# A change to a kernel

A Trainium2 kernel in Tile for eight cores. Each change is traced through the code before it is run; then its result is given, and at the end why.

## The reference

~~~python
import numpy as np
import jax
import jax.numpy as jnp
def _softmax(x, axis=-1):
    return jax.nn.softmax(x, axis=axis)
def _gelu(x):
    return jax.nn.gelu(x, approximate=True)
def _silu(x):
    return jax.nn.silu(x)
def _sigmoid(x):
    return jax.nn.sigmoid(x)
def _layernorm(x, axis=-1, eps=1e-05):
    m = jnp.mean(x, axis=axis, keepdims=True)
    v = jnp.var(x, axis=axis, keepdims=True)
    return (x - m) / jnp.sqrt(v + eps)
def _scatter_add(tgt, idx, src, axis=0):
    return tgt.at[idx].add(src)
def _segment_sum(src, seg, n):
    return jax.ops.segment_sum(src, seg, n)
kernel_name = 'mk_adaln_ffn_d1_seqx_r8_f84b39'
def setup_float32(seed: int=0):
    np.random.seed(seed)
    _w = jnp.asarray
    def _rec_inputs():
        import jax
        import jax.numpy as jnp
        _rk = jax.random.key(0)
        x = -8.015e-05 + 0.9999 * jax.random.normal(jax.random.fold_in(_rk, 1), (16, 128, 256), jnp.float32)
        _lenS = 128 - jax.random.randint(jax.random.fold_in(_rk, 7), (16,), 0, max(1, 128 // 4) + 1, jnp.int32)
        _lenS2 = 128 - jax.random.randint(jax.random.fold_in(_rk, 8), (16,), 0, max(1, 128 // 4) + 1, jnp.int32)
        cond_1024 = 0.00191187 + 0.999416 * jax.random.normal(jax.random.fold_in(_rk, 11), (16, 128), jnp.float32)
        return (x, cond_1024)
    x, cond_1024 = _rec_inputs()
    def _L0_cond_setup():
        import jax, jax.numpy as jnp
        import numpy as np
        B, N, V_DIM, Q_DIM = (32, 100, 256, 128)
        key = jax.random.key(0)
        k1, k2, k3, k4 = jax.random.split(key, 4)
        v = jax.random.normal(k1, (B, N, V_DIM), dtype=jnp.float32)
        q = jax.random.normal(k2, (B, Q_DIM), dtype=jnp.float32)
        W3 = jax.random.normal(k3, (Q_DIM, V_DIM), dtype=jnp.float32) * (1.0 / np.sqrt(Q_DIM))
        b3 = jnp.zeros((V_DIM,), dtype=jnp.float32)
        W2 = jax.random.normal(k4, (V_DIM, V_DIM), dtype=jnp.float32) * (1.0 / np.sqrt(V_DIM))
        b2 = jnp.zeros((V_DIM,), dtype=jnp.float32)
        return {'v': v, 'q': q, 'W3': W3, 'b3': b3, 'W2': W2, 'b2': b2}
    _L0_cond_all = _L0_cond_setup()
    _L0_cond_in = {k: v for k, v in _L0_cond_all.items() if k in ('W3', 'b3', 'W2', 'b2')}
    del _L0_cond_all
    def _L0_ffn_setup():
        import jax, jax.numpy as jnp
        import numpy as np
        EPS = 1e-05
        def _act_quant(x):
            scale = 127.0 / jnp.clip(jnp.max(jnp.abs(x), axis=-1, keepdims=True), EPS)
            return jnp.clip(jnp.round(x * scale), -128.0, 127.0) / scale
        def _weight_quant(w):
            scale = 1.0 / jnp.clip(jnp.mean(jnp.abs(w)), EPS)
            return jnp.clip(jnp.round(w * scale), -1.0, 1.0) / scale
        def _bitlinear(x, w):
            xq = x + jax.lax.stop_gradient(_act_quant(x) - x)
            wq = w + jax.lax.stop_gradient(_weight_quant(w) - w)
            return jnp.einsum('bsd,hd->bsh', xq, wq)
        key = jax.random.key(0)
        k1, k2, k3 = jax.random.split(key, 3)
        B, S, D, H = (4, 512, 256, 1024)
        x = jax.random.normal(k1, (B, S, D), dtype=jnp.float32)
        w1 = jax.random.normal(k2, (H, D), dtype=jnp.float32) * (1.0 / np.sqrt(D))
        w2 = jax.random.normal(k3, (D, H), dtype=jnp.float32) * (1.0 / np.sqrt(H))
        return {'x': x, 'w1': w1, 'w2': w2}
    _L0_ffn_all = _L0_ffn_setup()
    _L0_ffn_in = {k: v for k, v in _L0_ffn_all.items() if k in ('w1', 'w2')}
    del _L0_ffn_all
    return {'x': x, 'cond_1024': cond_1024, 'L0_cond_W3': _L0_cond_in['W3'], 'L0_cond_b3': _L0_cond_in['b3'], 'L0_cond_W2': _L0_cond_in['W2'], 'L0_cond_b2': _L0_cond_in['b2'], 'L0_ffn_w1': _L0_ffn_in['w1'], 'L0_ffn_w2': _L0_ffn_in['w2']}
def reference_float32(x, cond_1024, L0_cond_W3, L0_cond_b3, L0_cond_W2, L0_cond_b2, L0_ffn_w1, L0_ffn_w2):
    import jax
    import jax.numpy as jnp
    def _L0_cond_ref(v, q, W3, b3, W2, b2):
        import jax, jax.numpy as jnp
        import numpy as np
        B, N, V_DIM, Q_DIM = (32, 100, 256, 128)
        q_emb = jax.nn.relu(q @ W3 + b3)
        n = v.shape[1]
        v_sum = jnp.sum(v, axis=1, keepdims=True)
        x = (n * v + v_sum) * q_emb[:, None, :]
        return jax.nn.relu(x @ W2 + b2)
    def _L0_ffn_ref(x, w1, w2):
        import jax, jax.numpy as jnp
        import numpy as np
        EPS = 1e-05
        def _act_quant(x):
            scale = 127.0 / jnp.clip(jnp.max(jnp.abs(x), axis=-1, keepdims=True), EPS)
            return jnp.clip(jnp.round(x * scale), -128.0, 127.0) / scale
        def _weight_quant(w):
            scale = 1.0 / jnp.clip(jnp.mean(jnp.abs(w)), EPS)
            return jnp.clip(jnp.round(w * scale), -1.0, 1.0) / scale
        def _bitlinear(x, w):
            xq = x + jax.lax.stop_gradient(_act_quant(x) - x)
            wq = w + jax.lax.stop_gradient(_weight_quant(w) - w)
            return jnp.einsum('bsd,hd->bsh', xq, wq)
        h = _bitlinear(x, w1)
        h = jax.nn.gelu(h)
        return _bitlinear(h, w2)
    x = x + _L0_ffn_ref(_L0_cond_ref(x, cond_1024, L0_cond_W3, L0_cond_b3, L0_cond_W2, L0_cond_b2), L0_ffn_w1, L0_ffn_w2)
    return x
_drawn_inputs = setup_float32
def setup_float32(seed=0):
    import zlib
    import numpy as np
    out = dict(_drawn_inputs(seed))
    spreads = {'L0_cond_b3': (0.0, 0.1), 'L0_cond_b2': (0.0, 0.1)}
    factors = {}
    for name, (base, spread) in spreads.items():
        noise = np.random.default_rng([zlib.crc32(name.encode()), seed]).standard_normal(out[name].shape)
        drawn = base * np.exp(spread * noise) if base else spread * noise
        out[name] = jnp.asarray(drawn.astype(out[name].dtype))
    for name, factor in factors.items():
        out[name] = (out[name] * factor).astype(out[name].dtype)
    return out
def setup_inputs():
    return {k: jnp.asarray(v).astype(jnp.bfloat16) for k, v in setup_float32(0).items()}
def reference(**inputs):
    out = reference_float32(**{k: v.astype(jnp.float32) for k, v in inputs.items()})
    return jax.tree.map(lambda v: v.astype(jnp.bfloat16), out)
~~~

## The kernel

This version passes the check below.

~~~python
from concourse import bass, mybir
from concourse.libnrt import PhysicalAddress, logical_to_physical_core_id
from concourse.replica_groups import get_dma_mask_from_physical
F32 = mybir.dt.float32
BF = mybir.dt.bfloat16
FP16 = mybir.dt.float16
I16 = mybir.dt.int16
ALU = mybir.AluOpType
ACT = mybir.ActivationFunctionType
AX = mybir.AxisListType
ENG = mybir.EngineType
EPS = 1e-5
GROUPS = [list(range(8))]
SHARD = ("core_a", "core_b", "hbm")
def input_shard_spec():
    return {
        "x": (SHARD, None, None),
        "cond_1024": (SHARD, None),
        "L0_ffn_w1": (SHARD, None),
        "L0_ffn_w2": (None, SHARD),
    }
def kernel(tc, ins, outs):
    nc = tc.nc
    x, cond = ins["x"], ins["cond_1024"]
    W3, b3, W2, b2 = ins["L0_cond_W3"], ins["L0_cond_b3"], ins["L0_cond_W2"], ins["L0_cond_b2"]
    w1, w2 = ins["L0_ffn_w1"], ins["L0_ffn_w2"]
    out = outs[0]
    V, S, G, T, P = nc.vector, nc.scalar, nc.gpsimd, nc.tensor, nc.sync
    with (
        tc.tile_pool(name="sb", bufs=1) as sb,
        tc.tile_pool(name="ps", bufs=1, space=bass.MemoryType.PSUM) as ps,
    ):
        def sbt(shape, dt, name):
            return sb.tile(shape, dt, name=name)
        def bank(shape, dt, name, n):
            return ps.tile(shape, dt, name=name, tag=f"b{n}", bufs=1)
        recv1 = sbt([128, 8], F32, "recv1")
        recv2 = sbt([128, 8], F32, "recv2")
        w1r = [sbt([128, 8, 128], BF, f"w1r{n}") for n in range(2)]
        w1T = [sbt([128, 8, 128], BF, f"w1T{n}") for n in range(2)]
        w2T = sbt([128, 8, 256], BF, "w2T")
        every = [sbt([128, 8, 256], BF, f"every{t}") for t in range(2)]
        ov = out[:, :, :].rearrange("(r t) p d -> t p r d", t=2)
        with (
            tc.manual_schedule(engines={ENG.PE, ENG.Activation, ENG.DVE, ENG.Pool, ENG.SP}),
            tc.collective(
                replica_groups=GROUPS,
                shared_outs=[recv1[:], recv2[:], w1r[0][:], w1r[1][:], w2T[:], every[0][:], every[1][:]],
                sems=8,
            ) as cc,
        ):
            s_m1, s_m2, s_a, s_b, s_w2, *s_o = cc.sems
            w1s = sbt([128, 256], BF, "w1s")
            w2s = sbt([128, 2, 128], BF, "w2s")
            xs = sbt([128, 2, 256], BF, "xs")
            w2c = sbt([128, 2, 256], BF, "w2c")
            w3 = sbt([128, 256], BF, "w3")
            cT = sbt([128, 2], BF, "cT")
            b3T = sbt([128, 2], BF, "b3T")
            ones = sbt([128, 128], BF, "ones")
            V.memset(ones[:], 1.0)
            b2r = sbt([128, 256], BF, "b2r")
            V.memset(b2r[:], 0.0)
            P.dma_start(out=w1s[:], in_=w1[:, :])
            P.dma_start(out=xs[:], in_=x[:, :, :].rearrange("t p d -> p t d"))
            P.dma_start(out=w3[:], in_=W3[:, :])
            P.dma_start(out=cT[:], in_=cond[:, :].rearrange("t p -> p t"))
            P.dma_start(out=b3T[:], in_=b3[:].rearrange("(k p) -> p k", p=128))
            P.dma_start(out=b2r[0:1, :], in_=b2[:].rearrange("(a b) -> a b", a=1))
            P.dma_start(out=w2s[:], in_=w2[:, :].rearrange("(i p) h -> p i h", p=128))
            S.preload_act_table(ACT.Gelu_apprx_tanh)
            ident = sbt([128, 128], BF, "ident")
            G.affine_select(out=ident[:], in_=ones[:], compare_op=ALU.is_equal, fill=0.0,
                            base=0, pattern=[[-1, 128]], channel_multiplier=1)
            G.dma_start(out=w2c[:], in_=W2[:, :].rearrange("(k p) d -> p k d", p=128))
            onesN = sbt([128, 128], F32, "onesN")
            V.memset(onesN[:], 1.0 / 262144.0)
            floor = sbt([128, 8], F32, "floor")
            V.memset(floor[:, 0:7], -1.0)
            V.memset(floor[:, 7:8], EPS)
            p128 = sbt([128, 1], F32, "p128")
            V.memset(p128[:], 128.0)
            frac = sbt([128, 2], F32, "frac")
            V.memset(frac[:, 0:1], 1.0)
            V.memset(frac[:, 1:2], 1.0 / 127.0)
            mm = sbt([128, 128], BF, "mm")
            V.tensor_scalar(mm[:], ident[:], 128.0, 1.0, ALU.mult, ALU.add)
            identh = sbt([128, 128], FP16, "identh")
            V.tensor_copy(identh[:], ident[:])
            dum = bank([128, 128], F32, "dum", 6)
            def bcast(dst, src, sem):
                cc.remote_dma_broadcast_einops(dst, src, remote_sem=sem, repeat="R p f -> S p R f")
            def warm(n):
                for _ in range(n):
                    T.matmul(dum[:, 0:128], lhsT=ones[:], rhs=ones[:], start=True, stop=True)
            acc1 = sbt([128, 1], F32, "acc1")
            acc2 = sbt([128, 1], F32, "acc2")
            V.tensor_reduce(acc1[:], w1s[:], AX.X, ALU.add, apply_absolute_value=True)
            cc.remote_dma_broadcast_einops(recv1[:].rearrange("p (r f) -> p r f", f=1), acc1[:], remote_sem=s_m1, repeat="R p f -> S p R f")
            cc.wait_inc(s_m1, 16, acquire=[recv1[:]])
            pw1 = [bank([128, 2, 64], BF, f"pw1{n}", 1 + n) for n in range(2)]
            px = [bank([128, 2, 128], F32, f"px{k}", 3 + k) for k in range(2)]
            pq = [bank([128, 2], F32, f"pq{k}", 5 + 2 * k) for k in range(2)]
            wo = [sbt([128, 2, 64], BF, f"wo{n}") for n in range(2)]
            warm(17)
            for n in range(2):
                for k in range(2):
                    T.transpose(pw1[n][:, k, :], w1s[n * 64:n * 64 + 64, k * 128:(k + 1) * 128],
                                ident[n * 64:n * 64 + 64, n * 64:n * 64 + 64])
                S.activation(wo[n][:], pw1[n][:], ACT.Copy)
            bcast(w1r[0][:], wo[0][:].rearrange("p k h -> p (k h)"), s_a)
            cc.wait_inc(s_a, 16, acquire=[w1r[0][:]])
            bcast(w1r[1][:], wo[1][:].rearrange("p k h -> p (k h)"), s_b)
            cc.wait_inc(s_b, 16, acquire=[w1r[1][:]])
            warm(3)
            for t in range(2):
                for k in range(2):
                    T.matmul(px[k][:, t, :], lhsT=xs[:, t, k * 128:(k + 1) * 128], rhs=mm[:], start=True, stop=True)
            for k in range(2):
                T.matmul(pq[k][:], lhsT=w3[:, k * 128:(k + 1) * 128], rhs=cT[:], start=True, stop=True)
            warm(5)
            qe = [sbt([128, 2], F32, f"qe{k}") for k in range(2)]
            V.tensor_scalar(qe[0][:], pq[0][:], b3T[:, 0:1], 0.0, ALU.add, ALU.max)
            S.activation(qe[1][:], pq[1][:], ACT.Relu, bias=b3T[:, 1:2])
            xq = sbt([128, 2, 2, 128], BF, "xq")
            for t in range(2):
                V.tensor_scalar(xq[:, t, 0, :], px[0][:, t, :], qe[0][:, t:t + 1], None, ALU.mult)
                S.activation(xq[:, t, 1, :], px[1][:, t, :], ACT.Copy, scale=qe[1][:, t:t + 1])
            py = [bank([128, 256], F32, f"py{t}", 6 * t) for t in range(2)]
            pw2 = bank([128, 256], BF, "pw2", 2)
            p1 = bank([128, 2, 8], F32, "p1", 7)
            m1 = [sbt([128, 1], F32, f"m1{t}") for t in range(2)]
            r1 = [sbt([128, 1], F32, f"r1{t}") for t in range(2)]
            sc1 = [sbt([128, 1], F32, f"sc1{t}") for t in range(2)]
            yb = [sbt([128, 256], BF, f"yb{t}") for t in range(2)]
            yqT = sbt([128, 2, 2, 128], BF, "yqT")
            junk = [sbt([128, 256], BF, f"junk{t}") for t in range(2)]
            pyT = [bank([128, 2, 128], BF, f"pyT{t}", 3 + t) for t in range(2)]
            th = [sbt([128, 8], F32, f"th{i}") for i in range(2)]
            mean1, mean2 = th[0][:, 7:8], th[1][:, 7:8]
            rw = [sbt([128, 1], F32, f"rw{i}") for i in range(2)]
            wi = [sbt([128, 8, 128], I16, f"wi{n}") for n in range(2)]
            absw2 = sbt([128, 256], BF, "absw2")
            w2r = sbt([128, 256], BF, "w2r")
            w2i = sbt([128, 256], I16, "w2i")
            w2p = sbt([128, 256], BF, "w2p")
            def ymm(t):
                T.matmul(py[t][:], lhsT=ones[:], rhs=b2r[:], start=True, stop=False)
                for k in range(2):
                    T.matmul(py[t][:], lhsT=xq[:, t, k, :], rhs=w2c[:, k, :], start=False, stop=(k == 1))
            def wmean(i, recv):
                T.matmul(p1[:, i, :], lhsT=onesN[:], rhs=recv[:], start=True, stop=True)
            def wscan(i):
                V.tensor_tensor_scan(th[i][:], p1[:, i, :], floor[:], 0.0, ALU.add, ALU.max)
            def wrec(i):
                V.reciprocal(rw[i][:], th[i][:, 7:8])
            def kh(w, k):
                return w[:, :, k * 64:(k + 1) * 64]
            def yred(t):
                V.tensor_scalar(junk[t][:], py[t][:], 1.0 / 127.0, EPS / 127.0, ALU.mult, ALU.max, accum_out=m1[t][:])
            def ytr(t):
                for k in range(2):
                    T.transpose(pyT[t][:, k, :], yb[t][:, k * 128:(k + 1) * 128], ident[:])
            def yev(t):
                V.tensor_scalar(yqT[:, t, :, :], pyT[t][:], 128.0, 128.0, ALU.max, ALU.subtract)
            def yact(t):
                S.activation(yb[t][:], py[t][:], ACT.Identity, scale=r1[t][:], bias=p128[:])
            T.matmul(py[0][:], lhsT=ones[:], rhs=b2r[:], start=True, stop=False)
            for k in range(2):
                T.matmul(py[0][:], lhsT=xq[:, 0, k, :], rhs=w2c[:, k, :], start=False, stop=(k == 1))
            wmean(0, recv1)
            ymm(1)
            S.activation(absw2[:], w2s[:].rearrange("p i h -> p (i h)"), ACT.Abs, accum_out=acc2[:])
            bcast(recv2[:].rearrange("p (r f) -> p r f", f=1), acc2[:], s_m2)
            cc.wait_inc(s_m2, 16, acquire=[recv2[:]])
            for i in range(2):
                T.transpose(pw2[:, i * 128:(i + 1) * 128], w2s[:, i, :], ident[:])
            dum = bank([128, 128], F32, "dum2", 5)
            warm(8)
            yred(0)
            wscan(0)
            V.reciprocal(r1[0][:], m1[0][:])
            wrec(0)
            yact(0)
            S.activation(w2r[:], pw2[:], ACT.Copy)
            ytr(0)
            wmean(1, recv2)
            V.tensor_scalar(wi[0][:], w1r[0][:], rw[0][:], 1.0, ALU.mult, ALU.min)
            yred(1)
            V.tensor_scalar(w1T[0][:], wi[0][:], 1.0, -1.0, ALU.min, ALU.max)
            G.tensor_scalar(sc1[0][:], m1[0][:], mean1, 1.0, ALU.mult, ALU.mult)
            G.tensor_scalar(kh(wi[1], 0), kh(w1r[1], 0), rw[0][:], 0.0, ALU.mult, ALU.add)
            S.activation(kh(wi[1], 1), kh(w1r[1], 1), ACT.Copy, scale=rw[0][:])
            yev(0)
            V.reciprocal(r1[1][:], m1[1][:])
            wscan(1)
            V.tensor_scalar(w1T[1][:], wi[1][:], 1.0, -1.0, ALU.min, ALU.max)
            wrec(1)
            yact(1)
            G.tensor_scalar(sc1[1][:], m1[1][:], mean1, 1.0, ALU.mult, ALU.mult)
            G.tensor_scalar(w2i[:], w2r[:], rw[1][:], 0.0, ALU.mult, ALU.add)
            g = [sbt([128, 8, 128], F32, f"g{t}") for t in range(2)]
            m2 = [sbt([128, 2], F32, f"m2{t}") for t in range(2)]
            s2 = [sbt([128, 2], F32, f"s2{t}") for t in range(2)]
            r2 = [sbt([128, 1], F32, f"r2{t}") for t in range(2)]
            sc2 = [sbt([128, 1], F32, f"sc2{t}") for t in range(2)]
            hq = [sbt([128, 8, 128], FP16, f"hq{t}") for t in range(2)]
            hqT = [sbt([128, 8, 128], BF, f"hqT{t}") for t in range(2)]
            phb = {(0, 0): 1, (0, 1): 5, (1, 0): 6, (1, 1): 7}
            ptb = [3, 4, 1, 5]
            pob = [2, 6]
            pT, po = {}, {}
            def ffn1(t, n):
                ph = bank([128, 8, 64], F32, f"ph{t}{n}", phb[t, n])
                for k in range(2):
                    T.matmul(ph[:], lhsT=yqT[:, t, k, :], rhs=w1T[n][:, :, k * 64:(k + 1) * 64], start=(k == 0), stop=(k == 1))
                S.activation(g[t][:, :, n * 64:(n + 1) * 64], ph[:], ACT.Gelu_apprx_tanh, scale=sc1[t][:])
            def hmax(t, n):
                V.tensor_reduce(m2[t][:, n:n + 1], g[t][:, :, n * 64:(n + 1) * 64], AX.XY, ALU.max, apply_absolute_value=True)
            def hscale(t):
                V.tensor_tensor_scan(s2[t][:], m2[t][:], frac[:], EPS, ALU.max, ALU.mult)
                V.reciprocal(r2[t][:], s2[t][:, 1:2])
            def oscale(t):
                V.tensor_scalar(sc2[t][:], s2[t][:, 1:2], mean2, None, ALU.mult)
            def quant(e, t, a, b):
                e.tensor_scalar(hq[t][:, a:b, :], g[t][:, a:b, :], r2[t][:], 1536.0, ALU.mult, ALU.add)
            def quant_s(t, a, b):
                S.activation(hq[t][:, a:b, :], g[t][:, a:b, :], ACT.Copy, scale=r2[t][:], bias=1536.0)
            def tr(t, a):
                pT[t, a] = bank([128, 2, 128], FP16, f"pT{t}{a}", ptb[a // 2])
                for c in range(a, a + 2):
                    T.transpose(pT[t, a][:, c - a, :], hq[t][:, c, :], identh[:])
            def ev(t, a):
                V.tensor_scalar(hqT[t][:, a:a + 2, :], pT[t, a][:], 1536.0, None, ALU.subtract)
            def ev_s(t, a):
                S.activation(hqT[t][:, a:a + 2, :], pT[t, a][:], ACT.Copy, bias=-1536.0)
            border = [[4, 5, 0, 1, 6, 7, 2, 3], [0, 1, 2, 3, 4, 5, 6, 7]]
            def mm2(t, a, b, h=None):
                n = slice(0, 256) if h is None else slice(h * 128, h * 128 + 128)
                if a == 0:
                    po[t, h] = bank([128, n.stop - n.start], F32, f"po{t}{h}", pob[t] + (h or 0))
                for i in range(a, b):
                    c = border[t][i]
                    T.matmul(po[t, h][:], lhsT=hqT[t][:, c, :], rhs=w2T[:, c, n], start=(i == 0), stop=(i == 7))
            def outp(t, h=None):
                n = slice(0, 256) if h is None else slice(h * 128, h * 128 + 128)
                V.scalar_tensor_tensor(every[t][:, 0, n], po[t, h][:], sc2[t][:], xs[:, t, n], ALU.mult, ALU.add)
            ffn1(0, 0)
            ytr(1)
            yev(1)
            V.tensor_scalar(w2p[:], w2i[:], 1.0, -1.0, ALU.min, ALU.max)
            bcast(w2T[:], w2p[:], s_w2)
            cc.wait_inc(s_w2, 16, acquire=[w2T[:]])
            ffn1(0, 1)
            ffn1(1, 0)
            ffn1(1, 1)
            hmax(0, 0)
            hmax(0, 1)
            hscale(0)
            quant_s(0, 4, 6)
            quant(G, 0, 0, 2)
            quant_s(0, 6, 8)
            quant(G, 0, 2, 4)
            dum = bank([128, 128], F32, "dum3", 0)
            warm(6)
            for a in (4, 0, 6, 2):
                tr(0, a)
            hmax(1, 0)
            hmax(1, 1)
            ev_s(0, 4)
            ev_s(0, 0)
            ev(0, 6)
            V.tensor_tensor_scan(s2[1][:], m2[1][:], frac[:], EPS, ALU.max, ALU.mult)
            ev(0, 2)
            V.reciprocal(r2[1][:], s2[1][:, 1:2])
            oscale(0)
            quant(V, 1, 0, 4)
            quant(G, 1, 4, 8)
            oscale(1)
            mm2(0, 0, 8)
            for a in (0, 2, 4, 6):
                tr(1, a)
            outp(0)
            ev_s(1, 0)
            ev(1, 2)
            ev_s(1, 4)
            ev(1, 6)
            mm2(1, 0, 2, 0)
            mm2(1, 0, 2, 1)
            mm2(1, 2, 4, 0)
            mm2(1, 2, 4, 1)
            mm2(1, 4, 6, 0)
            mm2(1, 6, 8, 0)
            outp(1, 0)
            mm2(1, 4, 6, 1)
            mm2(1, 6, 8, 1)
            outp(1, 1)
            for arm in tc.SwitchCoreId([ENG.Pool, ENG.SP]):
                rank = arm.logical % 8
                base = arm.logical - rank
                root = logical_to_physical_core_id(base, arm.node_id_4)
                pa = PhysicalAddress.from_phys(root, node_id=arm.node_id_4)
                masks = [0] + [
                    get_dma_mask_from_physical(logical_to_physical_core_id(base + r, arm.node_id_4), root)
                    for r in range(1, 8)]
                incs = [bin(m).count("1") for m in masks]
                near = [r for r in range(1, 8) if incs[r] == 16]
                far = [r for r in range(1, 8) if incs[r] != 16]
                cuts = [near[:2], far[:3], near[2:] + far[3:]]
                sems = [s_m1, s_m2, s_a] + s_o
                parts = [(t, sems[3 * t + i], rs) for t in range(2) for i, rs in enumerate(cuts)]
                def store(t, rs):
                    while rs:
                        n = 1
                        while n < len(rs) and rs[n] - rs[n - 1] == rs[1] - rs[0]:
                            n += 1
                        sl = slice(rs[0], rs[n - 1] + 1, rs[1] - rs[0] if n > 1 else 1)
                        P.dma_start(out=ov[t][:, sl, :], in_=every[t][:, sl, :])
                        rs = rs[n:]
                if rank == 0:
                    store(0, [0])
                    for i, (t, sem, rs) in enumerate(parts):
                        if i == 2:
                            store(1, [0])
                        cc.wait_inc(sem, (1 + t) * sum(incs[r] for r in rs), acquire=[every[t][:, r, :] for r in rs])
                        store(t, sorted(rs))
                else:
                    for t in range(2):
                        sem = [p[1] for p in parts if p[0] == t and rank in p[2]][0]
                        for h in range(1 + t):
                            n = slice(0, 256) if t == 0 else slice(h * 128, h * 128 + 128)
                            cc.remote_dma(every[t][:, rank, n], every[t][:, 0, n], remote_sem=sem,
                                          pid=pa.pnc, routing_id=pa.rid, dma_engine_mask=masks[rank])
~~~

## The check

Each version is built for the chip and then run in the instruction-level simulator with its race detector on. The run must end, and the outputs must be finite and agree with the reference within bounds. A version can fail by a data race, a semaphore race, a deadlock, NaN or inf, wrong values, a read of memory that it has not written, or a refusal by the build. The simulator fills memory that was never written with NaN and refuses most reads of bytes that still belong to an earlier tile. Tile gives a tile its slot at its first write; tiles of one tag take their slots in the order in which the code first writes them, while other ready work may be reordered; a deadlock over slots is found when the kernel is built.

## Change 1, to the kernel above

~~~diff
--- before.py
+++ after.py
@@ -46,7 +46,7 @@
             tc.collective(
                 replica_groups=GROUPS,
                 shared_outs=[recv1[:], recv2[:], w1r[0][:], w1r[1][:], w2T[:], every[0][:], every[1][:]],
-                sems=8,
+                sems=12,
             ) as cc,
         ):
             s_m1, s_m2, s_a, s_b, s_w2, *s_o = cc.sems
@@ -306,9 +306,8 @@
                 incs = [bin(m).count("1") for m in masks]
                 near = [r for r in range(1, 8) if incs[r] == 16]
                 far = [r for r in range(1, 8) if incs[r] != 16]
-                cuts = [near[:2], far[:3], near[2:] + far[3:]]
                 sems = [s_m1, s_m2, s_a] + s_o
-                parts = [(t, sems[3 * t + i], rs) for t in range(2) for i, rs in enumerate(cuts)]
+                parts = [(0, sems[r - 1], [r]) for r in [1,2,4,5,3,6,7]] + [(1, sems[7], [1,2]), (1, sems[8], [4,5,6]), (1, sems[9], [3,7])]
                 def store(t, rs):
                     while rs:
                         n = 1
@@ -320,10 +319,12 @@
                 if rank == 0:
                     store(0, [0])
                     for i, (t, sem, rs) in enumerate(parts):
-                        if i == 2:
-                            store(1, [0])
+                        if i == 0:
+                            pass
                         cc.wait_inc(sem, (1 + t) * sum(incs[r] for r in rs), acquire=[every[t][:, r, :] for r in rs])
-                        store(t, sorted(rs))
+                        if t == 0 and i == 6:
+                            store(0, list(range(1, 8)))
+                        if t: store(t, sorted(rs))
                 else:
                     for t in range(2):
                         sem = [p[1] for p in parts if p[0] == t and rank in p[2]][0]
~~~

### Trace

1. The diff, hunk by hunk.
- `sems=8` becomes `sems=12`: the collective's semaphores, so `s_o` grows from 3 to 7.
- `cuts` is dropped and `parts` is written out. Ranks 1 to 7 each get their own semaphore at t=0. At t=1 there are groups [1,2], [4,5,6] and [3,7] on `sems[7]`, `sems[8]` and `sems[9]`.
- In rank 0's loop, `if i == 2: store(1, [0])` becomes `if i == 0: pass`.
- The unconditional `store(t, sorted(rs))` becomes `store(0, list(range(1, 8)))` at i=6 for t=0, plus a store per part for t=1. The buffers are `every[0]`, `every[1]` and the output.

2. Semaphore indices. The unpacking `s_m1, s_m2, s_a, s_b, s_w2, *s_o` takes 5 of 12, so `s_o` has 7. `sems = [s_m1, s_m2, s_a] + s_o` has 10 entries, indices 0 to 9. The new list uses r-1 from 0 to 6, then 7, 8 and 9. The highest index is 9, which is in range. The Trainium skill's overview gives 256 hardware semaphores per NeuronCore, of which some are reserved, and four more of them is small against that.

3. Do sender and receiver agree on the semaphore? Both sides read the same `parts`. On rank 1 at t=0, `[p[1] for p in parts if p[0] == t and rank in p[2]][0]` yields `sems[0]` = `s_m1`. Rank 5 at t=0 yields `sems[4]`, and rank 7 yields `sems[6]`. At t=1 rank 1 yields `sems[7]`, rank 5 `sems[8]`, and rank 7 `sems[9]`. Each rank from 1 to 7 appears exactly once per t: 1,2,4,5,3,6,7 at t=0, and 1,2 / 4,5,6 / 3,7 at t=1. No empty match is indexed.

4. Do the counts match? At t=0 a sender issues one `remote_dma` with its own mask, giving `incs[r]` increments. The wait is `(1 + 0) * incs[r]`. At t=1 a sender issues two, for h=0 and h=1, and the wait is `2 * sum(incs[r] for r in rs)`. For [1,2] that is 2*(incs[1]+incs[2]), which is the full total of everything sent to `sems[7]`. The same holds for [4,5,6] and [3,7]. Every wait asks for the complete total of its semaphore, so no partial count can meet it. The warning in the Trainium skill's DMA page about DMAs sharing a semaphore concerns intermediate values, and none is used here. No wait starves.

5. Can an output increment on a reused semaphore meet the earlier broadcast wait? Reused are `s_m1` (rank 1), `s_m2` (rank 2) and `s_a` (rank 3). Rank 1 sends `every[0]` after `outp(0)`, which needs `mm2(0, 0, 8)`, which reads `w2T` acquired by `cc.wait_inc(s_w2, 16, ...)`. That wait needs root's own broadcast of `w2p`. On root, `w2p` reads `w2i`, which reads `rw[1]`, which comes from `wmean(1, recv2)`, after the `s_m2` wait. Root's Vector queue has also run `wscan(0)`, which needs `recv1` after the `s_m1` wait, and `wi[0]` from `w1r[0]` after the `s_a` wait, both ahead of `w2p`. So all three early waits on root have been met before any such increment can leave. `s_b` and `s_w2` are not reused. The suspicion closes on that chain.

6. Slices of the stores. `store(0, [1..7])`: the difference is 1 and n grows to 7, so the slice is `slice(1, 8, 1)` and one DMA moves 7 rows. `store(1, [1, 2])` gives `slice(1, 3, 1)`. `store(1, [4, 5, 6])` gives `slice(4, 7, 1)`. `store(1, [3, 7])`: the difference is 4 and n = 2, so the slice is `slice(3, 8, 4)`, rows 3 and 7. All lie inside the 8 rows of `every[t]` and of `ov[t]`.

7. Are the rows landed when stored? The loop walks i = 0..6 with t=0 and ranks 1, 2, 4, 5, 3, 6, 7. At i=6 the wait for rank 7 is issued, then `store(0, 1..7)`, so all seven waits with their acquires come before the DMA. At i=7, 8 and 9 each wait precedes the store of exactly its own rows. No row is read early.

8. Coverage of the output. `ov` is `out` viewed as `"(r t) p d -> t p r d"` with t=2, so 16 blocks (t, r) must be written, all by rank 0; the other ranks only send. `store(0, [0])` writes (0,0). `store(0, 1..7)` writes (0,1) to (0,7). The t=1 stores write (1,1), (1,2), (1,4), (1,5), (1,6), (1,3) and (1,7). The sum is 1 + 7 + 7 = 15.

9. Which block is left, and does any line write it? The block is (1,0), that is `out[1]`, 128 x 256 values. Its only writer before was `store(1, [0])` at i == 2. The new branch is `if i == 0: pass`. No part contains rank 0, and the rank-0 arm has no `remote_dma`. `outp(1, 0)` and `outp(1, 1)` still fill `every[1][:, 0, :]` in SBUF, but nothing carries it to DRAM. The block is never written, on any schedule.

10. How this shows. No instruction of the kernel reads `out`, so there is no in-kernel refusal of an unwritten read. The run goes to its end, since all waits are met. Never-written memory holds NaN according to the check, so `out[1]` comes back as NaN and the finiteness test meets it. If the output buffer were instead pre-filled with something finite, the values would be wrong, which is the lesser possibility.

11. Weighing. Semaphore indices, totals, the reuse chain and the slices all hold, so no race or hang is expected. The missing store of rank 0's second block is certain. The forecast is a run that ends with a non-finite output in `out[1]`.

Verdict before the run: it produces NaN or inf (chance of passing: 3 in 100).

### Result

The version gave wrong values.

~~~text
AssertionError: relative error 2.104579e-01 > 2e-2
assert 0.21045794254953598 < 0.02
~~~

## Trying a fix

Step 9 found it: block (1,0) of `out` is never stored. The 2.104579e-01 against 2e-2 is likely that one block of 16 left at finite contents, the lesser possibility of step 10. A repair must restore `store(1, [0])`; `if i == 0: pass` is its place.

~~~diff
--- before.py
+++ after.py
@@ -320,6 +320,6 @@
                     store(0, [0])
                     for i, (t, sem, rs) in enumerate(parts):
-                        if i == 0:
-                            pass
+                        if i == 7:
+                            store(1, [0])
                         cc.wait_inc(sem, (1 + t) * sum(incs[r] for r in rs), acquire=[every[t][:, r, :] for r in rs])
                         if t == 0 and i == 6:
~~~

With `store(1, [0])` at i == 7, all 16 blocks are written. It follows the merged t=0 store and precedes every announced t=1 count, and it reads only the local row that `outp(1, 0)` and `outp(1, 1)` fill. No count or space changes, and no remote send depends on this DMA. The remaining risk is a second value fault hidden behind the first; matched semaphores and totals make that small. Chance of passing: 93 in 100.

The patched version passed the check.

The run bears out that the missing store was the fault, though not that its block held finite fill; the patched version was not run on a chip. The patch cures it and keeps the per-rank t=0 semaphores, the merged store and the t=1 grouping. Row 0 of t=1 is now issued after the last t=0 store; the kernel before the change issued it at `i == 2`, before that store.

## Why change 1 failed

Each block of `out` needs a store issued by rank 0, since the other ranks only send; the rule comes from the code. Before the change, `store(1, [0])` at `i == 2` supplied block (1,0), which no receive list holds; change 1 left `pass` there instead. Its position within the rank-0 arm is free, because the DMA reads row 0 of `every[1]` and Tile orders it behind `outp`. A chip would also leave `out[1]` unwritten (not run).

The trace in hindsight. Steps 8 and 9 reached the cause. Step 10 went wrong on the symptom: "Never-written memory holds NaN according to the check, so `out[1]` comes back as NaN". It carried the fill of never-written memory over to the output tensor. The failed assertion is a finite relative error, which points to the case that the step ranked lesser. Step 11 and the verdict repeat the error when they forecast a non-finite output.

Steps 5 and 7 treat `cc.wait_inc` as something the core executes and passes. By default it only declares that the semaphore will gain a count and holds no engine; this core's later accesses to the acquired buffers wait for that count. Step 5 still closes through readers: `wmean(0, recv1)`, `wmean(1, recv2)` and the read of `w1r[0]` precede `w2p` by data or Vector order. Step 7 closes because `store(0, list(range(1, 8)))` reads all seven acquired rows, and each later t=1 store reads the rows acquired for its own part. The run of the patched version showed no second fault.

To carry over. When a change regroups output stores, list every (t, r) block the output view holds and match each to a remaining store, including the root's own rows, which no receive list contains. Treat an unwritten output block as a fault, but do not assume it shows as NaN.
